# A change to a kernel

A Trainium2 kernel in raw Bass. Each change is traced through the code before it is run; then its result is given, and at the end why.

## The inputs

From the reference program:

~~~python
kernel_name = 'mk_decoder_preln_d4_seqx_r8_71f38a'
~~~

The reference program's inputs, by name, type and shape:

~~~text
x: float32 [32, 64, 128]
ctx_1024: float32 [32, 64, 128]
fside_BxS2_0: float32 [32, 64]
mask_BxS2_ff1: float32 [32, 64]
L0_attn_W: float32 [128, 384]
L0_attn_b: float32 [384]
L0_xattn_ig_kernel: float32 [384, 4]
L0_xattn_ig_bias: float32 [4]
L0_xattn_fg_kernel: float32 [384, 4]
L0_xattn_fg_bias: float32 [4]
L0_xattn_outnorm_weight: float32 [4, 32]
L0_ffn_clip_x: float32 [1]
L0_ffn_clip_down: float32 [1]
L0_ffn_w_gate: float32 [352, 128]
L0_ffn_w_up: float32 [352, 128]
L0_ffn_w_down: float32 [128, 352]
L1_attn_Wq: float32 [128, 128]
L1_attn_bq: float32 [128]
L1_attn_Wk: float32 [128, 128]
L1_attn_bk: float32 [128]
L1_attn_Wv: float32 [128, 128]
L1_attn_bv: float32 [128]
L1_attn_Wo: float32 [128, 128]
L1_attn_bo: float32 [128]
L1_attn_gamma: float32 [16]
L1_xattn_Wq: float32 [128, 128]
L1_xattn_Wk: float32 [128, 32]
L1_xattn_Wv: float32 [128, 32]
L1_xattn_Wo: float32 [128, 128]
L1_xattn_time_bias_weight: float32 []
L1_ffn_ln1_w: float32 [128]
L1_ffn_ln1_b: float32 [128]
L1_ffn_ln2_w: float32 [128]
L1_ffn_ln2_b: float32 [128]
L1_ffn_conv_w: float32 [128, 1, 3]
L1_ffn_attn_w: float32 [128, 384]
L1_ffn_proj_w: float32 [128, 128]
L1_ffn_router_w: float32 [128, 4]
L1_ffn_expert_wv: float32 [4, 128, 1024]
L1_ffn_expert_proj: float32 [4, 512, 128]
L2_attn_W_qkv: float32 [128, 384]
L2_xattn_W: float32 [128, 256]
L2_xattn_b: float32 [128]
L2_ffn_centroids: float32 [8, 128]
L2_ffn_W1: float32 [8, 128, 512]
L2_ffn_b1: float32 [8, 512]
L2_ffn_W2: float32 [8, 512, 128]
L2_ffn_b2: float32 [8, 128]
L3_attn_W_in: float32 [3072, 128]
L3_attn_b_in: float32 [3072]
L3_attn_W_out: float32 [128, 1024]
L3_attn_b_out: float32 [128]
L3_xattn_W_v: float32 [128, 128]
L3_xattn_b_v: float32 [128]
L3_xattn_W_k: float32 [128, 128]
L3_xattn_b_k: float32 [128]
L3_xattn_W_q: float32 [128, 128]
L3_xattn_b_q: float32 [128]
L3_xattn_W_o: float32 [128, 128]
L3_xattn_b_o: float32 [128]
L3_ffn_gate_w: float32 [64, 128]
L3_ffn_gate_b: float32 [64]
L3_ffn_expert_w: float32 [64, 128, 128]
L3_ffn_expert_b: float32 [64, 128]
~~~

## The kernel

This version passes the check below. Parts that the changes do not touch are left out, as marked.

~~~python
from contextlib import ExitStack
import numpy as np
import concourse.bass as bass
from concourse import mybir
from concourse.alu_op_type import AluOpType as ALU
ACT = mybir.ActivationFunctionType
F32 = mybir.dt.float32
BF16 = mybir.dt.bfloat16
I32 = mybir.dt.int32
AX = mybir.AxisListType.X
RMAX = bass.bass_isa.ReduceOp.max
NSEQ, SEQ, D = 32, 64, 128
P = 128
TILES = NSEQ * SEQ // P
TPG = 4
GROUPS = TILES // TPG
BPG = 2 * TPG
TOK = TPG * P
# ... lines 19 to 21 left out
E2, DFF2 = 8, 512
E3 = 64
# ... lines 24 to 41 left out
STEP0 = {"l1x": 0, "l1f": 8, "l3a": 16, "l3x": 24}
D_STEPS, D_SHIFTS = 32, 24
# ... lines 44 to 50 stand in the diff
        out[name] = (at, n)
        at += n
# ... lines 53 to 55 left out
        self.sem, self.per, self.made = sem, per, 0
    def at(self, g, k):
        return g * self.per + (k + 1)
class Own:
    def __init__(self, eng, sig, g):
        self.eng, self.sig, self.g, self.last = eng, sig, g, None
    def did(self, ins, sig=None):
        sig = sig or self.sig
        ins.then_inc(sig.sem, 1)
        self.last = (sig, sig.made)
        sig.made += 1
        return ins
    def sync(self):
        sig, k = self.last
        self.eng.wait_ge(sig.sem, sig.at(self.g, k))
class Banks:
# ... lines 72 to 75 left out
    def claim(self, pe, g, key, reader):
        u = len(self.claims)
        if u >= BANKS:
            before = self.claims[u - BANKS]
            self.wait_read(pe, g, before)
        self.claims.append(key)
        self.slot[key] = u % BANKS
        self.reader[key] = reader
        return self.psum[:, u % BANKS, :]
    def fill(self, key, ins):
        reader = self.reader[key]
        self.read_no[key] = (reader, self.counts[reader])
        self.counts[reader] += 1
        self.fill_no[key] = self.filled.made
        self.filled.made += 1
        ins.then_inc(self.filled.sem, 1)
    def wait_read(self, eng, g, key):
        reader, k = self.read_no[key]
        eng.wait_ge(self.read[reader].sem, self.read[reader].at(g, k))
    def take(self, eng, g, key):
        eng.wait_ge(self.filled.sem, self.filled.at(g, self.fill_no[key]))
        return self.psum[:, self.slot[key], :]
    def done(self, own, key, ins):
        reader, k = self.read_no[key]
        sig = self.read[reader]
        assert sig.made == k, (key, sig.made, k)
        own.did(ins, sig)
def build(nc, io, out, stop=99):
# ... lines 104 to 107 left out
    with ExitStack() as ctx:
# ... lines 109 to 111 left out
        def sig(name, per):
            if name not in sems:
                sems[name] = Signal(ctx.enter_context(nc.semaphore(name)), per)
            assert sems[name].per == per, name
            return sems[name]
# ... lines 117 to 120 left out
        C = {n: consts[:, o:o + k] for n, (o, k) in OC.items()}
# ... lines 122 to 124 left out
        x_all = sb("x_all", [P, TILES, D])
        xg = sb("xg", [P, TPG, D])
        y_g = sb("y_g", [P, TPG, D])
# ... lines 128 to 130 left out
        xnT = sb("xnT", [P, TOK])
        ctxT = sb("ctxT", [P, TOK])
# ... lines 133 to 150 left out
        t_a = sb("t_a", [P, 3, TOK])
# ... lines 152 to 170 left out
        b2sb = sb("b2sb", [E2, D])
        b3sb = sb("b3sb", [E3, D])
# ... lines 173 to 178 left out
        small = sb("small", [P, 8, 64])
# ... lines 180 to 183 left out
        bm3 = sb("bm3", [P, 4])
# ... lines 185 to 187 left out
        g4b, g4c, onehot, pick_f = (a.rearrange("p (j e) -> p j e", j=TPG) for a in
                                    (qT[:, 0:256], qT[:, 256:512], oT[:, 0:256], oT[:, 256:512]))
        picked = pick_f.bitcast(I32)
        gT = kT[0:E3, :]
        mlw = sb("mlw", [P, 10, 16])
        bigD = t_b[:, 0:2, :].rearrange("p a t -> p (a t)").rearrange("p (j n) -> p j n", j=TPG)
        oraw = region_c[:, 2048:2048 + TPG * 132].rearrange("p (j h d) -> p j h d", j=TPG, h=4)
# ... lines 195 to 197 left out
        def banks(phase, uses, act, dve):
            return Banks(sig(phase + "_psum_filled", uses), sig(phase + "_psum_read_by_act", act),
# ... lines 200 to 206 stand in the diff
        def wait_load(eng, name, g=0, n=1):
            eng.wait_ge(loaded(name, n).sem, loaded(name, n).at(g, 16 * n - 1))
        def settle(eng):
            eng.nop(nofuse=True)
# ... lines 211 to 216 left out
        def _(pe):
            ident = C["ident"]
            def mm(o, l, r, start=True, stop=True):
                return nc.tensor.matmul(o, l, r, start=start, stop=stop)
            def tr(o, i):
                n = i.shape[0]
                return nc.tensor.transpose(o, i, ident[0:n, 0:n])
            def tile(ap, j):
                return ap[:, P * j:P * j + P]
# ... lines 226 to 238 left out
            def full(B, g, key, w, rhs, reader):
                b = B.claim(pe, g, key, reader)
                B.fill(key, mm(b[:, :], w, rhs))
            def token_rows(B, g, key, lhs, rhs, n, reader="dve"):
                b = B.claim(pe, g, key, reader)
                for j in range(TPG):
                    ins = mm(b[:, n * j:n * j + n], tile(lhs, j), rhs)
                B.fill(key, ins)
# ... lines 247 to 268 left out
            def single_head(B, g, t, wqkv, n_ln, xn_sig, shift_exp):
# ... lines 270 to 284 left out
                for j in range(TPG):
                    ins = mm(b[:, P * j:P * j + P], probsT[:, 0, P * j:P * j + P], v_tm[:, j, :])
# ... lines 287 to 296 stand in the diff
                        for e in range(2):
# ... lines 298 to 310 stand in the diff
                def w_rows(j):
                    b = A_.claim(pe, g, ("l0x", "w", j), "dve")
                    A_.fill(("l0x", "w", j), mm(b[:, 0:256], C["blockones"], bigD[:, j, :]))
# ... lines 314 to 320 left out
                def outer(j):
# ... lines 322 to 324 left out
                    A_.wait_read(pe, g, ("l0x", "cT", j))
                    for p in range(2):
                        for e in range(2):
                            ins = mm(b[64 * e:64 * e + 64, 66 * p:66 * p + 66],
# ... lines 329 to 336 stand in the diff
                    if j == 0:
                        pe.wait_ge(sig("b_xq", 1).sem, sig("b_xq", 1).at(g, 0))
                    return t_a[:, 1, P * j:P * j + P]
                turn(B_, g, "xiT", src)
                B_.wait_read(pe, g, "xiT")
# ... lines 342 to 353 left out
            def values(g, t, src, w):
                b = D_.claim(pe, g, (t, "v"), "dve")
                for s in range(BPG):
                    for e in range(2):
                        ins = mm(b[64 * e:64 * e + 64, 64 * s:64 * s + 64], seq(src, s), w[:, 64 * e:64 * e + 64])
                D_.fill((t, "v"), ins)
            def mix(g, t, s, pT):
# ... lines 361 to 370 left out
                if i == 3:
                    D_.fill(key, ins)
            def project_out(g, t, w):
                D_.wait_read(pe, g, (t, "o", 1))
# ... lines 375 to 382 stand in the diff
                    r = slice(32 * i, 32 * i + 32)
                    for tt in range(2):
                        for e in range(2):
                            q = 2 * (2 * J + tt) + e
                            ins = mm(b[64 * e:64 * e + 64, 256 * tt:256 * tt + 256], seq(qT, q)[r, :],
                                     mT[r, :, SEQ * q:SEQ * q + SEQ])
                    D_.fill((t, "s", s), ins)
                def probs_turn(s):
                    b = D_.claim(pe, g, (t, "pT", s), "act")
                    pe.wait_ge(sig("d_exp", D_STEPS).sem, sig("d_exp", D_STEPS).at(g, STEP0[t] + s))
                    for p in range(4):
                        ins = tr(b[:, P * p:P * p + P], soft[:, s % 4, P * p:P * p + P])
                    D_.fill((t, "pT", s), ins)
                for i in range(12):
                    if i < 8:
                        scores(i)
                    if 2 <= i < 10:
                        probs_turn(i - 2)
                    if i >= 4:
                        s = i - 4
                        D_.wait_read(pe, g, (t, "pT", s))
                        if s == 0:
                            D_.wait_read(pe, g, (t, "v"))
                        mix(g, t, s, lambda tt, p, e: probsT[:, s % 4, 256 * tt + P * p + 64 * e:256 * tt + P * p + 64 * e + 64])
            with nc.tensor.Fori(0, GROUPS) as g:
# ... lines 408 to 416 left out
                for n in range(10):
# ... lines 418 to 426 left out
                    if n >= 2:
                        s = n - 2
                        D_.wait_read(pe, g, (t, "s", s))
# ... lines 430 to 442 stand in the diff
                CONV = sig("d_conv", 1)
# ... lines 444 to 451 left out
                for i, name in enumerate("qk"):
                    def src(j):
                        if i == 0:
# ... lines 455 to 461 stand in the diff
                D_.wait_read(pe, g, (t, "xnT"))
                token_rows(D_, g, (t, "router"), xnT, C["router"], E1)
# ... lines 464 to 494 left out
                for e in range(E2 + 1):
                    if e < E2:
                        for c in range(4):
                            full(D_, g, (t, "up", e, c), w2a_e[:, e, P * c:P * c + P], xnT[:, :], "act")
# ... lines 499 to 514 stand in the diff
                    t = ("l3a", hh)
# ... lines 516 to 529 left out
                    pe.wait_ge(QK.sem, QK.at(g, 8 * hh + 7))
# ... lines 531 to 543 left out
                    def probs_turn(j):
                        b = D_.claim(pe, g, (t, "pT", j), "act")
                        pe.wait_ge(sig("d_exp", D_STEPS).sem, sig("d_exp", D_STEPS).at(g, STEP0["l3a"] + 4 * hh + 2 * (j // 2) + 1))
# ... lines 547 to 569 left out
                    for j in range(TPG):
                        for c in range(4):
                            ins = mm(b[:, P * j:P * j + P], oT3[:, c, P * j:P * j + P],
# ... lines 573 to 584 stand in the diff
                D_.wait_read(pe, g, (t, "xnT"))
                token_rows(D_, g, (t, "gate"), xnT, C["gate3"], E3)
                wait_load(pe, "exp3", g)
# ... lines 588 to 605 stand in the diff
                if got != want:
                    print("BANKS", got, want)
        @block.scalar
        def _(act):
            def run(own, o, i, f=ACT.Copy, sig_=None, **k):
                own.did(nc.scalar.activation(o, i, f, **k), sig_)
            def evac(B, own, g, key, o, width=512, view=None, rows=slice(0, P), f=ACT.Identity, **k):
                b = B.take(act, g, key)[rows, 0:width]
                B.done(own, key, nc.scalar.activation(o, view(b) if view else b, f, **k))
            def masked(B, own, g, key, bias):
                b = B.take(act, g, key)
                for r in range(4):
                    ins = nc.scalar.activation(mT[:, r, :], b[:, :], ACT.Identity, scale=C["headmask"][:, r:r + 1],
                                               **({"bias": bias[:, r:r + 1]} if bias is not None else {}))
                    if r < 3:
                        own.did(ins)
                B.done(own, key, ins)
# ... lines 623 to 633 left out
            T = sig("setup_tdiff", 2)
            for i in range(2):
                act.wait_ge(T.sem, T.at(0, i))
                run(own, tbias[:, 8 * i:8 * i + 8, :], tbias[:, 8 * i:8 * i + 8, :], ACT.Ln,
                    sig("setup_tlog", 2), bias=1.0)
            with nc.scalar.Fori(0, GROUPS) as g:
                own = Own(act, sig("a_act", 1), g)
# ... lines 641 to 653 stand in the diff
                    run(own, soft[:, j, 0:256], soft[:, j, 0:256], ACT.Exp, DEX)
                def turned(j):
                    evac(A_, own, g, (t, "cT", j), probsT[:, j, 0:256], 256)
# ... lines 657 to 663 left out
            with nc.scalar.Fori(0, GROUPS) as g:
                own = Own(act, sig("b_act", 0), g)
                evac(B_, own, g, "xiT", xiT[:, :], bias=C_negmagic)
                for c in range(NCH0):
                    if c == 0:
                        act.wait_ge(sig("b_scales", 1).sem, 1)
                    evac(B_, own, g, ("gate", c), soft[0:FF0C, c, :], rows=slice(0, FF0C), f=ACT.Silu,
                         scale=wsc[0:FF0C, 8 + c:9 + c])
# ... lines 672 to 675 left out
            def softmax_heads(own, g, t):
                SH, EX = sig("d_shift", D_SHIFTS), sig("d_exp", D_STEPS)
                def exps(s):
                    if t == "l3x":
                        D_.wait_read(act, g, (t, "s", s))
                        run(own, soft[:, s % 4, :], soft[:, s % 4, :], ACT.Exp, EX, scale=SC8)
                    else:
                        act.wait_ge(SH.sem, SH.at(g, STEP0[t] + s))
                        run(own, soft[:, s % 4, :], soft[:, s % 4, :], ACT.Exp, EX)
                def turned(s):
                    evac(D_, own, g, (t, "pT", s), probsT[:, s % 4, :])
                for i in range(10):
                    if i < 8:
                        exps(i)
                    if i >= 2:
                        turned(i - 2)
            with nc.scalar.Fori(0, GROUPS) as g:
                own = Own(act, sig("d_act", D_OWN["act"]), g)
                t = "l1a"
                evac(D_, own, g, (t, "xnT"), xnT[:, :])
                masked(D_, own, g, (t, "q"), bm1)
# ... lines 697 to 705 stand in the diff
                evac(D_, own, g, (t, "xnT"), hpad[:, :, 2:SEQ + 2], view=lambda b: b.rearrange("p (s t) -> p s t", s=BPG),
                     scale=C["ln1w"], bias=C["ln1b"])
                evac(D_, own, g, (t, "q"), qT[:, :], scale=SC8)
# ... lines 709 to 723 left out
                for e in range(E2):
                    if e >= 2:
                        D_.take(act, g, (t, "down", e - 2))
# ... lines 727 to 733 stand in the diff
                    SH, EX = sig("d_shift", D_SHIFTS), sig("d_exp", D_STEPS)
                    def exps(j):
                        act.wait_ge(SH.sem, SH.at(g, STEP0["l3a"] + 4 * hh + j))
# ... lines 737 to 740 left out
                    def o_turned(j):
                        evac(D_, own, g, (t, "oT", j), oT3[:, :, P * j:P * j + P],
                             view=lambda b: b.rearrange("p (c t) -> p c t", c=4))
# ... lines 744 to 752 stand in the diff
                evac(D_, own, g, (t, "xnT"), xnT[:, :])
                evac(D_, own, g, (t, "oneT"), gT[:, :], rows=slice(0, E3))
        @block.vector
        def _(dve):
# ... lines 757 to 783 left out
            def heads(ap, h):
                return ap.rearrange("p (h d) -> p h d", h=h)
            def single_head(B, own, g, t, bv, dst, shift, exp):
# ... lines 787 to 807 left out
                for j in range(TPG):
                    ins = V.scalar_tensor_tensor(dst[:, j, :], b[:, P * j:P * j + P], small[:, 2, j:j + 1], dst[:, j, :],
                                                 ALU.mult, ALU.add)
                    if j < TPG - 1:
# ... lines 812 to 821 stand in the diff
            own.sync()
# ... lines 823 to 844 left out
            for i, w in enumerate((wg_nat, wu_nat)):
                sc = wsc[0:FF0C, 4 * i:4 * i + 4]
# ... lines 847 to 857 left out
            sc = wsc[:, 16:17]
# ... lines 859 to 882 left out
            with V.Fori(0, GROUPS) as g:
                own = Own(dve, sig("a_dve", D_OWN["a"]), g)
                XN = sig("a_xn", 12)
                own.did(V.tensor_copy(xg[:, :, :], x_all[:, bass.ds(g * TPG, TPG), :]))
                own.sync()
                norm(own, g, xg, xn, "a", 0, XN)
# ... lines 889 to 898 stand in the diff
                own.did(V.scalar_tensor_tensor(ml(0), gates[:, :, 4:8], -1.0, gates[:, :, 4:8], ALU.mult, ALU.max), sig("a_absf", 1))
                dve.wait_ge(sig("a_softplus", 1).sem, sig("a_softplus", 1).at(g, 0))
                own.did(V.scalar_tensor_tensor(ml(3), gates[:, :, 4:8], 0.0, ml(2), ALU.min, ALU.subtract), sig("a_logf", 1))
# ... lines 902 to 922 left out
                own.did(V.tensor_tensor(mlw[:, 8, :], mlw[:, 4, :], mlw[:, 6, :], ALU.add), sig("a_maxlog", 1))
# ... lines 924 to 961 stand in the diff
                settle(dve)
                own.did(V.tensor_copy(x_all[:, bass.ds(g * TPG, TPG), :], xg[:, :, :]))
                norm(own, g, xg, xn, "a", 3, XN)
# ... lines 965 to 979 left out
            with V.Fori(0, GROUPS) as g:
# ... lines 981 to 984 left out
                for c in range(NCH0):
                    b = B_.take(dve, g, ("up", c))
                    B_.wait_read(dve, g, ("gate", c))
# ... lines 988 to 1016 left out
            def values(own, g, t, bias):
                b = D_.take(dve, g, (t, "v"))
                for e in range(2):
                    r = slice(64 * e, 64 * e + 64)
                    o = vbd[r, :, :, e, 0:8]
                    i = b[r, :].rearrange("p (s q d) -> p s q d", s=BPG, q=8)
                    if bias is None:
                        ins = V.tensor_copy(o, i)
                    else:
                        ins = V.tensor_tensor(o, i, bc(bias[r, :].rearrange("p (q d) -> p q d", q=8).unsqueeze(1), [64, BPG, 8, 8]), ALU.add)
                    if e == 0:
                        own.did(ins)
                D_.done(own, (t, "v"), ins)
            def head_out(own, g, t, J):
                b = D_.take(dve, g, (t, "o", J))
                o = b[:, 0:288].rearrange("p (h d) -> p h d", h=32)
                dst = heads(o_tm[:, 2 * J:2 * J + 2, :].rearrange("p t d -> p (t d)"), 32)
                f = rs[:, J, :]
                if t == "l1a":
                    if J == 0:
                        dve.wait_ge(sig("decay_ready", 1).sem, 1)
                        own.did(V.tensor_copy(rs[:, :, :].rearrange("p a (t h) -> p (a t) h", t=2), bc(decay[:, :].unsqueeze(1), [P, 4, 16])))
                        own.sync()
                else:
# ... lines 1041 to 1053 stand in the diff
                m_all = bc(m.unsqueeze(3), [P, 2, 4, SEQ])
                if mask is None:
                    own.did(V.tensor_reduce(m, b, AX, ALU.max))
# ... lines 1057 to 1065 left out
            def softmax_heads(own, g, t):
                for i in range(8):
                    if t == "l1x":
                        mask = bc(tbias[:, bass.ds(g * TPG + 2 * (i // 4), 2), :].unsqueeze(2), [P, 2, 4, SEQ])
                    else:
                        mask = causal2 if t == "l1f" else None
                    soft_step(own, g, (t, "s", i), i % 4, soft[:, i % 4, :].rearrange("p (t h k) -> p t h k", t=2, h=4), mask)
                head_out(own, g, t, 0)
                head_out(own, g, t, 1)
            with V.Fori(0, GROUPS) as g:
                own = Own(dve, sig("d_dve", D_OWN["dve"]), g)
                XN = sig("d_xn", 4 * 10)
                own.did(V.tensor_copy(xg[:, :, :], x_all[:, bass.ds(g * TPG, TPG), :]))
                own.sync()
# ... lines 1080 to 1085 stand in the diff
                                                              bc(C["tri01"].unsqueeze(1), [P, 8, SEQ]), ALU.mult))
# ... lines 1087 to 1098 stand in the diff
                norm(own, g, y_g, xn, "d", 3, XN)
                D_.wait_read(dve, g, (t, "xnT"))
# ... lines 1101 to 1107 left out
                for i in range(2):
                    b = D_.take(dve, g, (t, "qk", i))
                    src = heads(b, 64)
                    dst = heads(t_b[:, i, :], 64)
                    tmp = heads(t_a[:, i, :], 64)
                    own.did(V.tensor_tensor(dst, src, bc(C["cos8"].unsqueeze(1), [P, 64, 8]), ALU.mult))
                    own.did(V.tensor_tensor(tmp[:, :, 0:4], src[:, :, 4:8], bc(C["sin8"][:, 0:4].unsqueeze(1), [P, 64, 4]), ALU.mult))
                    D_.done(own, (t, "qk", i), V.tensor_tensor(tmp[:, :, 4:8], src[:, :, 0:4], bc(C["sin8"][:, 4:8].unsqueeze(1), [P, 64, 4]), ALU.mult))
                    own.sync()
# ... lines 1117 to 1123 stand in the diff
                lg = g4[:, :, 0:E1]
                D_.done(own, (t, "router"), V.tensor_copy(lg, heads(b[:, 0:TPG * E1], TPG)))
# ... lines 1126 to 1149 left out
                wait_load(dve, "ctxT_d", g)
                own.did(V.tensor_reduce(small[:, 5, 0:BPG], heads(ctxT[:, :], BPG), AX, ALU.add))
                own.sync()
                own.did(V.tensor_scalar(heads(t_a[:, 0, :], BPG), bc(small[:, 5, 0:BPG].unsqueeze(2), [P, BPG, SEQ]), 1.0 / SEQ,
                                        None, ALU.mult), sig("d_ctxmean", 1))
# ... lines 1155 to 1161 stand in the diff
                D_.done(own, (t, "cent"), V.tensor_scalar(g4[:, :, 0:E2], heads(b[:, 0:TPG * E2], TPG), -1.0, 88.0, ALU.mult, ALU.min))
                own.sync()
                own.did(V.memset(small[:, 6, 0:1], 0.0), sig("d_cent", 1))
# ... lines 1165 to 1184 left out
                own.did(V.reciprocal(small[:, 3, 0:TPG], small[:, 2, 0:TPG]))
                own.sync()
                own.did(V.tensor_tensor(one2, one2, bc(small[:, 3, 0:TPG].unsqueeze(2), [P, TPG, E2]), ALU.mult), sig("d_gates2", 1))
# ... lines 1188 to 1196 stand in the diff
                    for k, names in enumerate((("b3q", "b3qs"), ("b3k", "b3ks"))):
                        for c in range(4):
                            n = 8 * hh + 4 * k + c
# ... lines 1200 to 1208 left out
                    for i in range(4):
                        b = D_.take(dve, g, (t, "v", i))
                        for e in range(2):
                            r = slice(64 * e, 64 * e + 64)
                            bias = C["b3v"][r, 256 * hh:256 * hh + 256].rearrange("p (q d) -> p q d", q=4)
# ... lines 1214 to 1221 left out
                    for j in range(TPG):
                        EX = sig("d_exp", D_STEPS)
                        dve.wait_ge(EX.sem, EX.at(g, STEP0["l3a"] + 4 * hh + 2 * (j // 2) + 1))
                        own.did(V.tensor_reduce(rs[:, j % 2, 0:8], heads(soft[:, j, :], 8), AX, ALU.add))
                        own.sync()
                        own.did(V.reciprocal(rs[:, j % 2, 8:16], rs[:, j % 2, 0:8]))
                        b = D_.take(dve, g, (t, "o", j))
# ... lines 1229 to 1240 stand in the diff
                D_.done(own, (t, "gate"), V.tensor_tensor(g4[:, :, :], heads(b[:, 0:TPG * E3], TPG),
                                                          bc(C["gate3b"].unsqueeze(1), [P, TPG, E3]), ALU.add))
# ... lines 1243 to 1245 left out
                own.did(V.tensor_copy(picked[:, :, :], onehot[:, :, :]), sig("d_pick", 1))
                own.sync()
                dve.wait_ge(sig("d_acc_zero", 1).sem, sig("d_acc_zero", 1).at(g, 0))
                for c in range(E3 // 4):
                    for j in range(TPG):
                        b = D_.take(dve, g, (t, "e", c, j))
                        if c:
                            D_.wait_read(dve, g, (t, "e", c - 1, j))
# ... lines 1254 to 1268 stand in the diff
            G = nc.gpsimd
# ... lines 1270 to 1303 left out
            with G.Fori(0, GROUPS) as g:
# ... lines 1305 to 1314 left out
                for hh in range(2):
                    if hh:
                        D_.take(pool, g, (("l3a", 0), "s", TPG - 1))
                    for k in range(2):
                        for c in range(4):
                            n = 8 * hh + 4 * k + c
                            D_.wait_read(pool, g, (("l3a", hh), "p", k, c, 1))
# ... lines 1322 to 1328 left out
        def _(sp):
            def dma(o, i, name, n=1):
                sp.dma_start(o, i).then_inc(loaded(name, n).sem, 16)
# ... lines 1332 to 1350 left out
            sp.wait_ge(sig("vbd0_blank", 1).sem, 1)
            load_vbd0(0)
            dma(wd[:, :], io["wd"], "wd")
            dma(b2sb[:, :], io["b2"], "b2b3", 2)
            dma(b3sb[:, :], io["b3"], "b2b3", 2)
            with sp.Fori(0, GROUPS) as g:
                A_.take(sp, g, ("l0x", "gates"))
                load_ctxT("ctxT_a", g + 1)
                A_.take(sp, g, ("l0x", "o", TPG - 1))
                load_vbd0(g + 1)
            wait_load(sp, "ctxT_a", GROUPS)
            load_ctxT("ctxT_d", 0)
# ... lines 1363 to 1366 left out
            with sp.Fori(0, GROUPS) as g:
# ... lines 1368 to 1371 left out
                D_.take(sp, g, ("l3x", "v"))
# ... lines 1373 to 1379 stand in the diff
            wait_load(sp, "exp2", GROUPS, 2)
            wait_load(sp, "exp1", GROUPS, 2)
            wait_load(sp, "b2b3", 0, 2)
            wait_load(sp, "out", GROUPS - 1)
# ... lines 1384 to 1412 left out
def kernel(**inputs):
# ... lines 1414 to 1426 left out
        return np.repeat(w.reshape(D, 4, 1, 8), 4, axis=2).reshape(D, D)
# ... lines 1428 to 1464 left out
    ctxT = np.concatenate([flat.T, flat[0:TOK].T], axis=1)
# ... lines 1466 to 1489 left out
~~~

## The check

Each version is built for the chip and then run in the instruction-level simulator with its race detector on. The run must end, and the outputs must be finite and agree with the reference within bounds. A version can fail by a data race, a semaphore race, a deadlock, NaN or inf, wrong values, a read of memory that it has not written, or a refusal by the build. The simulator fills memory that was never written with NaN and refuses most reads of bytes that still belong to an earlier tile.

## Change 1, to the kernel above

~~~diff
--- before.py
+++ after.py
@@ -44,7 +44,7 @@
 SC64 = 64.0 ** -0.5
 N_NORMS = {"a": 4, "d": 11}
 D_BANKS = (324, 115, 209)
-D_OWN = {"a": 50, "act": 12, "dve": 235, "pool": 12}
+D_OWN = {"a": 52, "act": 12, "dve": 234, "pool": 12}
 def offsets(parts):
     at, out = 0, {}
     for name, n in parts:
@@ -200,7 +200,7 @@
                          sig(phase + "_psum_read_by_dve", dve), psum)
         def bc(ap, shape):
             return ap.to_broadcast(shape)
-        S_, A_, B_, C_, D_ = (banks("setup", 9, 0, 9), banks("a", 26, 17, 9), banks("b", 9, 5, 4),
+        S_, A_, B_, C_, D_ = (banks("setup", 9, 0, 9), banks("a", 27, 17, 10), banks("b", 9, 5, 4),
                               banks("c", 1, 0, 1), banks("d", *D_BANKS))
         def loaded(name, n=1):
             return sig("loaded_" + name, 16 * n)
@@ -287,10 +287,12 @@
                 B.fill((t, "o"), ins)
             with nc.tensor.Fori(0, GROUPS) as g:
                 single_head(A_, g, "l0a", C["w0_qkv"], 0, sig("a_xn", 12), sig("a_exp", 1))
+                wait_load(pe, "ctxT_a", g)
+                token_rows(A_, g, ("l0x", "ctx_gates"), ctxT, C["w0_gates"][:, 8:16], 8)
                 norm_turn(A_, g, ("l0x", "xnT"), sig("a_xn", 12), 1)
                 A_.wait_read(pe, g, ("l0x", "xnT"))
-                wait_load(pe, "ctxT_a", g)
-                for h in range(4):
+                token_rows(A_, g, ("l0x", "gates"), xnT, C["w0_gates"][:, 0:8], 8)
+                def head_scores(h):
                     b = A_.claim(pe, g, ("l0x", "qk", h), "act")
                     r = slice(32 * h, 32 * h + 32)
                     for j in range(TPG):
@@ -298,13 +300,7 @@
                             ins = mm(b[64 * e:64 * e + 64, 64 * j:64 * j + 64], seq(xnT, 2 * j + e)[r, :],
                                      seq(ctxT, 2 * j + e)[r, :])
                     A_.fill(("l0x", "qk", h), ins)
-                b = A_.claim(pe, g, ("l0x", "gates"), "dve")
-                for j in range(TPG):
-                    o = b[:, 8 * j:8 * j + 8]
-                    mm(o, tile(xnT, j), C["w0_gates"][:, 0:8], True, False)
-                    mm(o, tile(ctxT, j), C["w0_gates"][:, 8:16], False, False)
-                    ins = mm(o, tile(ctxT, j), C["w0_gates"][:, 16:24], False, True)
-                A_.fill(("l0x", "gates"), ins)
+                head_scores(0); head_scores(1)
                 b = A_.claim(pe, g, ("l0x", "cum"), "dve")
                 pe.wait_ge(sig("a_logf", 1).sem, sig("a_logf", 1).at(g, 0))
                 A_.fill(("l0x", "cum"), mm(b[:, 0:16], C["tri_bd"], mlw[:, 3, :]))
@@ -329,8 +325,9 @@
                                      probsT[:, j, P * p + 64 * e:P * p + 64 * e + 64],
                                      vbd0[:, 2 * j + e, p, :, :])
                     A_.fill(("l0x", "o", j), ins)
+                head_scores(2)
                 pe.wait_ge(sig("a_wdiag", 1).sem, sig("a_wdiag", 1).at(g, 0))
-                w_rows(0); w_rows(1); w_rows(2); w_rows(3)
+                w_rows(0); head_scores(3); w_rows(1); w_rows(2); w_rows(3)
                 cT(0); cT(1); outer(0); cT(2); outer(1); cT(3); outer(2); outer(3)
             with nc.tensor.Fori(0, GROUPS) as g:
                 def src(j):
@@ -375,8 +372,8 @@
                 turn(D_, g, (t, "oT"), lambda j: o_tm[:, j, :])
                 D_.wait_read(pe, g, (t, "oT"))
                 token_rows(D_, g, (t, "out"), oT, w, D)
-            def softmax_heads(g, t, v_src):
-                D_.wait_read(pe, g, (t, "k"))
+            def softmax_heads(g, t, last):
+                D_.wait_read(pe, g, (t, last))
                 def scores(s):
                     J, i = divmod(s, 4)
                     b = D_.claim(pe, g, (t, "s", s), "dve")
@@ -430,13 +427,13 @@
                         mix(g, t, s, lambda tt, p, e: probsT[:, s % 4, P * (2 * tt + e) + 64 * p:P * (2 * tt + e) + 64 * p + 64])
                 project_out(g, t, C["w1o"])
                 t = "l1x"
+                wait_load(pe, "ctxT_d", g)
+                full(D_, g, (t, "k"), C["x1k"], ctxT[:, :], "act")
+                values(g, t, ctxT, C["x1v"])
                 norm_turn(D_, g, (t, "xnT"), XN, 1)
-                wait_load(pe, "ctxT_d", g)
                 D_.wait_read(pe, g, (t, "xnT"))
                 full(D_, g, (t, "q"), C["x1q"], xnT[:, :], "act")
-                full(D_, g, (t, "k"), C["x1k"], ctxT[:, :], "act")
-                values(g, t, ctxT, C["x1v"])
-                softmax_heads(g, t, None)
+                softmax_heads(g, t, "q")
                 project_out(g, t, C["x1o"])
                 t = "l1f"
                 norm_turn(D_, g, (t, "xnT"), XN, 2)
@@ -455,7 +452,7 @@
                             pe.wait_ge(ROPE.sem, ROPE.at(g, j // 2))
                         return t_b[:, j // 2, 256 * (j % 2) + P * i:256 * (j % 2) + P * i + P]
                     turn(D_, g, (t, name), src)
-                softmax_heads(g, t, None)
+                softmax_heads(g, t, "k")
                 project_out(g, t, C["f1o"])
                 t = "l1m"
                 norm_turn(D_, g, (t, "xnT"), XN, 3)
@@ -499,16 +496,18 @@
                     if e >= 1:
                         D_.wait_read(pe, g, (t, "up", e - 1, 3))
                         down(e - 1, w2b_e)
-                b = D_.claim(pe, g, (t, "gT"), "act")
-                pe.wait_ge(sig("d_gates2", 1).sem, sig("d_gates2", 1).at(g, 0))
-                for j in range(TPG):
-                    ins = tr(b[0:E2, P * j:P * j + P], g4c[:, j, 0:E2])
-                D_.fill((t, "gT"), ins)
-                b = D_.claim(pe, g, (t, "bias"), "dve")
-                D_.wait_read(pe, g, (t, "gT"))
-                for j in range(TPG):
-                    ins = mm(b[:, P * j:P * j + P], gT[0:E2, P * j:P * j + P], b2sb[:, :])
-                D_.fill((t, "bias"), ins)
+                    if e == 2:
+                        b = D_.claim(pe, g, (t, "gT"), "act")
+                        pe.wait_ge(sig("d_gates2", 1).sem, sig("d_gates2", 1).at(g, 0))
+                        for j in range(TPG):
+                            ins = tr(b[0:E2, P * j:P * j + P], g4c[:, j, 0:E2])
+                        D_.fill((t, "gT"), ins)
+                    if e == 3:
+                        b = D_.claim(pe, g, (t, "bias"), "dve")
+                        D_.wait_read(pe, g, (t, "gT"))
+                        for j in range(TPG):
+                            ins = mm(b[:, P * j:P * j + P], gT[0:E2, P * j:P * j + P], b2sb[:, :])
+                        D_.fill((t, "bias"), ins)
                 norm_turn(D_, g, ("l3a", "xnT"), XN, 7)
                 D_.wait_read(pe, g, ("l3a", "xnT"))
                 for hh in range(2):
@@ -573,12 +572,12 @@
                                      C["w3o"][:, P * (4 * hh + c):P * (4 * hh + c) + P], c == 0, c == 3)
                     D_.fill((t, "out"), ins)
                 t = "l3x"
+                full(D_, g, (t, "k"), C["x3k"], ctxT[:, :], "act")
+                values(g, t, ctxT, C["x3v"])
                 norm_turn(D_, g, (t, "xnT"), XN, 8)
                 D_.wait_read(pe, g, (t, "xnT"))
                 full(D_, g, (t, "q"), C["x3q"], xnT[:, :], "act")
-                full(D_, g, (t, "k"), C["x3k"], ctxT[:, :], "act")
-                values(g, t, ctxT, C["x3v"])
-                softmax_heads(g, t, None)
+                softmax_heads(g, t, "q")
                 project_out(g, t, C["x3o"])
                 t = "l3m"
                 norm_turn(D_, g, (t, "xnT"), XN, 9)
@@ -588,18 +587,20 @@
                 for c in range(E3 // 4):
                     for j in range(TPG):
                         full(D_, g, (t, "e", c, j), tile(xnT, j), w3_e[:, 512 * c:512 * c + 512], "dve")
-                b = D_.claim(pe, g, (t, "oneT"), "act")
-                PICK = sig("d_pick", 1)
-                pe.wait_ge(PICK.sem, PICK.at(g, 0))
-                settle(pe)
-                for j in range(TPG):
-                    ins = tr(b[0:E3, P * j:P * j + P], onehot[:, j, :])
-                D_.fill((t, "oneT"), ins)
-                b = D_.claim(pe, g, (t, "bias"), "dve")
-                D_.wait_read(pe, g, (t, "oneT"))
-                for j in range(TPG):
-                    ins = mm(b[:, P * j:P * j + P], gT[0:E3, P * j:P * j + P], b3sb[:, :])
-                D_.fill((t, "bias"), ins)
+                    if c == 4:
+                        b = D_.claim(pe, g, (t, "oneT"), "act")
+                        PICK = sig("d_pick", 1)
+                        pe.wait_ge(PICK.sem, PICK.at(g, 0))
+                        settle(pe)
+                        for j in range(TPG):
+                            ins = tr(b[0:E3, P * j:P * j + P], onehot[:, j, :])
+                        D_.fill((t, "oneT"), ins)
+                    if c == 5:
+                        b = D_.claim(pe, g, (t, "bias"), "dve")
+                        D_.wait_read(pe, g, (t, "oneT"))
+                        for j in range(TPG):
+                            ins = mm(b[:, P * j:P * j + P], gT[0:E3, P * j:P * j + P], b3sb[:, :])
+                        D_.fill((t, "bias"), ins)
             for B in (S_, A_, B_, C_, D_):
                 got = (len(B.claims), B.counts["act"], B.counts["dve"])
                 want = (B.filled.per, B.read["act"].per, B.read["dve"].per)
@@ -641,13 +642,13 @@
                 single_head(A_, own, g, "l0a", sig("a_shift", 1), sig("a_exp", 1), C["b0q"], C["b0k"])
                 t = "l0x"
                 evac(A_, own, g, (t, "xnT"), xnT[:, :])
+                act.wait_ge(sig("a_absf", 1).sem, sig("a_absf", 1).at(g, 0))
+                run(own, mlw[:, 1, :], mlw[:, 0, :], ACT.Exp, scale=-1.0)
+                own.sync()
+                run(own, mlw[:, 2, :], mlw[:, 1, :], ACT.Ln, sig("a_softplus", 1), bias=1.0)
                 for h in range(4):
                     evac(A_, own, g, (t, "qk", h), probsT[:, :, 256 + 64 * h:320 + 64 * h], 256,
                          lambda b: b.rearrange("p (j n) -> p j n", j=TPG))
-                act.wait_ge(sig("a_absf", 1).sem, sig("a_absf", 1).at(g, 0))
-                run(own, mlw[:, 1, :], mlw[:, 0, :], ACT.Exp, scale=-1.0)
-                own.sync()
-                run(own, mlw[:, 2, :], mlw[:, 1, :], ACT.Ln, sig("a_softplus", 1), bias=1.0)
                 DSH, DEX = sig("a_dshift", 4), sig("a_dexp", 4)
                 def decay_exp(j):
                     act.wait_ge(DSH.sem, DSH.at(g, j))
@@ -697,9 +698,9 @@
                 evac(D_, own, g, (t, "k"), kT[:, :], bias=C["b1k"])
                 evac(D_, own, g, (t, "oT"), oT[:, :])
                 t = "l1x"
+                masked(D_, own, g, (t, "k"), None)
                 evac(D_, own, g, (t, "xnT"), xnT[:, :])
                 evac(D_, own, g, (t, "q"), qT[:, :], scale=SC8)
-                masked(D_, own, g, (t, "k"), None)
                 softmax_heads(own, g, t)
                 evac(D_, own, g, (t, "oT"), oT[:, :])
                 t = "l1f"
@@ -727,7 +728,8 @@
                     for c in range(4):
                         evac(D_, own, g, (t, "up", e, c), acts[:, e % 2, c, :], f=ACT.Gelu,
                              bias=C["b1g"][:, 4 * e + c:4 * e + c + 1])
-                evac(D_, own, g, (t, "gT"), gT[0:E2, :], rows=slice(0, E2))
+                    if e == 2:
+                        evac(D_, own, g, (t, "gT"), gT[0:E2, :], rows=slice(0, E2))
                 evac(D_, own, g, ("l3a", "xnT"), xnT[:, :])
                 for hh in range(2):
                     t = ("l3a", hh)
@@ -744,9 +746,9 @@
                     exps(0); exps(1); turned(0); exps(2); exps(3); turned(1); turned(2); o_turned(0); turned(3)
                     o_turned(1); o_turned(2); o_turned(3)
                 t = "l3x"
+                masked(D_, own, g, (t, "k"), bm3)
                 evac(D_, own, g, (t, "xnT"), xnT[:, :])
                 evac(D_, own, g, (t, "q"), qT[:, :], bias=C["b3xq"])
-                masked(D_, own, g, (t, "k"), bm3)
                 softmax_heads(own, g, t)
                 evac(D_, own, g, (t, "oT"), oT[:, :])
                 t = "l3m"
@@ -812,10 +814,12 @@
                         own.did(ins)
                 B.done(own, (t, "o"), ins)
                 own.sync()
-            own = Own(dve, sig("setup_dve", 23), 0)
+            own = Own(dve, sig("setup_dve", 24), 0)
             wait_load(dve, "consts")
             wait_load(dve, "wa")
             own.did(V.memset(gm[:, 0:4], 0.0))
+            wg = C["w0_gates"]
+            own.did(V.tensor_tensor(wg[:, 8:16], wg[:, 8:16], wg[:, 16:24], ALU.add))
             own.did(V.tensor_scalar(small[:, 0, 0:TILES], C["mask"], -1.0, 1e9, ALU.add, ALU.mult))
             b = S_.take(dve, 0, "ct")
             S_.done(own, "ct", V.tensor_copy(small[:, 1, 0:TILES], b[:, 0:TILES]))
@@ -889,10 +893,13 @@
                 single_head(A_, own, g, "l0a", C["b0v"], xg, sig("a_shift", 1), sig("a_exp", 1))
                 norm(own, g, xg, xn, "a", 1, XN)
                 t = "l0x"
+                ctx_gates, gates = (small[:, i, 0:32].rearrange("p (j k) -> p j k", j=TPG) for i in (5, 4))
+                b = A_.take(dve, g, (t, "ctx_gates"))
+                A_.done(own, (t, "ctx_gates"), V.tensor_tensor(ctx_gates, b[:, 0:32].rearrange("p (j k) -> p j k", j=TPG),
+                                                               bc(C["gate0b"].unsqueeze(1), [P, TPG, 8]), ALU.add))
                 b = A_.take(dve, g, (t, "gates"))
-                gates = small[:, 4, 0:32].rearrange("p (j k) -> p j k", j=TPG)
-                A_.done(own, (t, "gates"), V.tensor_tensor(gates, b[:, 0:32].rearrange("p (j k) -> p j k", j=TPG),
-                                                           bc(C["gate0b"].unsqueeze(1), [P, TPG, 8]), ALU.add))
+                own.sync()
+                A_.done(own, (t, "gates"), V.tensor_tensor(gates, b[:, 0:32].rearrange("p (j k) -> p j k", j=TPG), ctx_gates, ALU.add))
                 own.sync()
                 def ml(i):
                     return mlw[:, i, :].rearrange("p (j h) -> p j h", j=TPG)
@@ -924,38 +931,37 @@
                 weigh(2); weigh(3)
                 sc = 32.0 ** -0.5
                 A_.wait_read(dve, g, (t, "o", 3))
-                own.did(V.scalar_tensor_tensor(ml(7), oraw[:, :, :, 32], -1.0, oraw[:, :, :, 32], ALU.mult, ALU.max))
-                dve.wait_ge(sig("a_expmax", 1).sem, sig("a_expmax", 1).at(g, 0))
-                own.sync()
-                own.did(V.scalar_tensor_tensor(mlw[:, 7, :], mlw[:, 7, :], sc, mlw[:, 9, :], ALU.mult, ALU.max))
-                own.sync()
-                own.did(V.tensor_scalar(mlw[:, 7, :], mlw[:, 7, :], 1e-6, None, ALU.add))
-                own.sync()
-                own.did(V.reciprocal(mlw[:, 7, :], mlw[:, 7, :]))
-                own.sync()
-                own.did(V.tensor_scalar(mlw[:, 7, :], mlw[:, 7, :], sc, None, ALU.mult))
-                own.sync()
                 h = heads(t_a[:, 0, :], 16)
                 sq = heads(t_a[:, 1, :], 16)
+                o16 = oraw[:, :, :, 0:32].rearrange("p j h d -> p (j h) d")
                 def per_head(i):
                     return bc(mlw[:, i, :].unsqueeze(2), [P, 16, 32])
-                own.did(V.tensor_tensor(h, oraw[:, :, :, 0:32].rearrange("p j h d -> p (j h) d"), per_head(7), ALU.mult))
-                own.sync()
-                own.did(V.tensor_reduce(mlw[:, 6, :], h, AX, ALU.add))
-                own.sync()
+                own.did(V.scalar_tensor_tensor(ml(7), oraw[:, :, :, 32], -1.0, oraw[:, :, :, 32], ALU.mult, ALU.max))
+                own.did(V.tensor_reduce(mlw[:, 6, :], o16, AX, ALU.add))
+                dve.wait_ge(sig("a_expmax", 1).sem, sig("a_expmax", 1).at(g, 0))
+                own.sync()
+                own.did(V.scalar_tensor_tensor(mlw[:, 7, :], mlw[:, 7, :], sc, mlw[:, 9, :], ALU.mult, ALU.max))
                 own.did(V.tensor_scalar(mlw[:, 6, :], mlw[:, 6, :], 1.0 / 32.0, None, ALU.mult))
                 own.sync()
-                own.did(V.tensor_tensor(h, h, per_head(6), ALU.subtract))
-                own.sync()
+                own.did(V.tensor_scalar(mlw[:, 7, :], mlw[:, 7, :], 1e-6, None, ALU.add))
+                own.did(V.tensor_tensor(h, o16, per_head(6), ALU.subtract))
+                own.sync()
+                own.did(V.reciprocal(mlw[:, 7, :], mlw[:, 7, :]))
                 own.did(V.tensor_tensor(sq, h, h, ALU.mult))
                 own.sync()
+                own.did(V.tensor_scalar(mlw[:, 7, :], mlw[:, 7, :], sc, None, ALU.mult))
                 own.did(V.tensor_reduce(mlw[:, 8, :], sq, AX, ALU.add))
                 own.sync()
-                own.did(V.tensor_scalar(mlw[:, 8, :], mlw[:, 8, :], 1.0 / 32.0, 1e-6, ALU.mult, ALU.add), sig("a_var", N_NORMS["a"]))
+                own.did(V.tensor_tensor(mlw[:, 6, :], mlw[:, 7, :], mlw[:, 7, :], ALU.mult))
+                own.sync()
+                own.did(V.scalar_tensor_tensor(mlw[:, 8, :], mlw[:, 8, :], 1.0 / 32.0, mlw[:, 6, :], ALU.mult, ALU.mult))
+                own.sync()
+                own.did(V.tensor_scalar(mlw[:, 8, :], mlw[:, 8, :], 1e-6, None, ALU.add), sig("a_var", N_NORMS["a"]))
+                own.did(V.tensor_tensor(heads(t_a[:, 0, :], 4), heads(t_a[:, 0, :], 4), bc(C["onw"].unsqueeze(1), [P, TPG, D]), ALU.mult))
                 dve.wait_ge(sig("a_rstd", N_NORMS["a"]).sem, sig("a_rstd", N_NORMS["a"]).at(g, 2))
-                own.did(V.tensor_tensor(h, h, per_head(0), ALU.mult))
-                own.sync()
-                own.did(V.tensor_tensor(heads(t_a[:, 0, :], 4), heads(t_a[:, 0, :], 4), bc(C["onw"].unsqueeze(1), [P, TPG, D]), ALU.mult))
+                own.did(V.tensor_tensor(mlw[:, 7, :], mlw[:, 7, :], mlw[:, 0, :], ALU.mult))
+                own.sync()
+                own.did(V.tensor_tensor(h, h, per_head(7), ALU.mult))
                 own.sync()
                 own.did(V.tensor_tensor(xg[:, :, :], xg[:, :, :], heads(t_a[:, 0, :], 4), ALU.add))
                 own.sync()
@@ -1041,13 +1047,13 @@
                     own.did(V.reciprocal(f, o[:, :, 8]))
                     own.sync()
                 D_.done(own, (t, "o", J), V.tensor_tensor(dst, o[:, :, 0:8], bc(f.unsqueeze(2), [P, 32, 8]), ALU.mult))
-            def add_out(own, g, key, dst, bias):
+            def add_out(own, g, key, dst):
                 b = D_.take(dve, g, key)
                 D_.done(own, key, V.tensor_tensor(dst[:, :, :], dst[:, :, :], heads(b, TPG), ALU.add))
                 own.sync()
-                if bias is not None:
-                    own.did(V.tensor_tensor(dst[:, :, :], dst[:, :, :], bc(bias.unsqueeze(1), [P, TPG, D]), ALU.add))
-                    own.sync()
+            def add_bias(own, dst, bias):
+                own.did(V.tensor_tensor(dst[:, :, :], dst[:, :, :], bc(bias.unsqueeze(1), [P, TPG, D]), ALU.add))
+                own.sync()
             def soft_step(own, g, key, slot, s, mask):
                 b = D_.take(dve, g, key).rearrange("p (t h k) -> p t h k", t=2, h=4)
                 m = mx[:, slot, :].rearrange("p (t h) -> p t h", t=2)
@@ -1080,6 +1086,7 @@
                 t = "l1a"
                 norm(own, g, xg, xn, "d", 0, XN)
                 values(own, g, t, C["b1v"])
+                add_bias(own, xg, C["b1o"])
                 for n in range(8):
                     b = D_.take(dve, g, (t, "s", n))
                     D_.done(own, (t, "s", n), V.tensor_tensor(heads(probsT[:, n % 4, :], 8), heads(b, 8),
@@ -1087,12 +1094,12 @@
                     if n == 5:
                         head_out(own, g, t, 0)
                 head_out(own, g, t, 1)
-                add_out(own, g, (t, "out"), xg, C["b1o"])
+                add_out(own, g, (t, "out"), xg)
                 t = "l1x"
                 norm(own, g, xg, xn, "d", 1, XN)
                 values(own, g, t, None)
                 softmax_heads(own, g, t)
-                add_out(own, g, (t, "out"), xg, None)
+                add_out(own, g, (t, "out"), xg)
                 t = "l1f"
                 norm(own, g, xg, y_g, "d", 2, None)
                 own.sync()
@@ -1117,7 +1124,7 @@
                     own.did(V.tensor_tensor(dst, dst, tmp, ALU.add), sig("d_rope8", 2))
                 values(own, g, t, None)
                 softmax_heads(own, g, t)
-                add_out(own, g, (t, "out"), y_g, None)
+                add_out(own, g, (t, "out"), y_g)
                 t = "l1m"
                 norm(own, g, y_g, xn, "d", 4, XN)
                 b = D_.take(dve, g, (t, "router"))
@@ -1155,7 +1162,8 @@
                 norm(own, g, xg, xn, "d", 5, XN)
                 single_head(D_, own, g, "l2a", None, xg, sig("d_shift2", 1), sig("d_exp2", 1))
                 norm(own, g, xg, xn, "d", 6, XN)
-                add_out(own, g, ("l2x", "out"), xg, C["x2bias"])
+                add_bias(own, xg, C["x2bias"])
+                add_out(own, g, ("l2x", "out"), xg)
                 t = "l2m"
                 norm(own, g, xg, xn, "d", 7, XN)
                 b = D_.take(dve, g, (t, "cent"))
@@ -1188,9 +1196,12 @@
                 own.sync()
                 for e in range(E2):
                     combine(e, xg, g4c)
-                own.sync()
-                add_out(own, g, (t, "bias"), xg, None)
+                    if e == 2:
+                        own.sync()
+                        add_out(own, g, (t, "bias"), xg)
+                own.sync()
                 norm(own, g, xg, xn, "d", 8, XN)
+                add_bias(own, xg, C["b3o"])
                 QK = sig("d_rope64", 16)
                 for hh in range(2):
                     t = ("l3a", hh)
@@ -1229,12 +1240,13 @@
                         own.sync()
                         D_.done(own, (t, "o", j), V.tensor_tensor(heads(o3[:, j, :], 8), heads(b, 8),
                                                                   bc(rs[:, j % 2, 8:16].unsqueeze(2), [P, 8, 64]), ALU.mult))
-                    add_out(own, g, (t, "out"), xg, C["b3o"] if hh else None)
+                    add_out(own, g, (t, "out"), xg)
                 t = "l3x"
                 norm(own, g, xg, xn, "d", 9, XN)
                 values(own, g, t, C["b3xv"])
+                add_bias(own, xg, C["b3xo"])
                 softmax_heads(own, g, t)
-                add_out(own, g, (t, "out"), xg, C["b3xo"])
+                add_out(own, g, (t, "out"), xg)
                 t = "l3m"
                 norm(own, g, xg, xn, "d", 10, XN)
                 b = D_.take(dve, g, (t, "gate"))
@@ -1254,15 +1266,14 @@
                         settle(dve)
                         D_.done(own, (t, "e", c, j), V.copy_predicated(
                             heads(soft[:, j, :], 4), bc(picked[:, j, 4 * c:4 * c + 4].unsqueeze(2), [P, 4, D]), heads(b, 4)))
+                    if c == 5:
+                        add_out(own, g, (t, "bias"), xg)
                 own.sync()
                 acc = heads(t_a[:, 0, :], TPG)
                 for j in range(TPG):
                     own.did(V.tensor_reduce(acc[:, j, :], soft[:, j, :].rearrange("p (a d) -> p d a", a=4), AX, ALU.add))
                 own.sync()
-                own.did(V.tensor_tensor(acc, acc, xg[:, :, :], ALU.add))
-                b = D_.take(dve, g, (t, "bias"))
-                own.sync()
-                D_.done(own, (t, "bias"), V.tensor_tensor(x_all[:, bass.ds(g * TPG, TPG), :], heads(b, TPG), acc, ALU.add))
+                own.did(V.tensor_tensor(x_all[:, bass.ds(g * TPG, TPG), :], xg[:, :, :], acc, ALU.add), sig("d_x_done", 1))
                 own.sync()
         @block.gpsimd
         def _(pool):
@@ -1373,7 +1384,7 @@
                 load_ctxT("ctxT_d", g + 1)
                 D_.take(sp, g, ("l3m", "e", E3 // 4 - 1, TPG - 1))
                 load_exp1()
-                D_.wait_read(sp, g, ("l3m", "bias"))
+                sp.wait_ge(sig("d_x_done", 1).sem, sig("d_x_done", 1).at(g, 0))
                 dma(x_out[:, bass.ds(g * TPG, TPG), :], x_all[:, bass.ds(g * TPG, TPG), :], "out")
             wait_load(sp, "vbd0", GROUPS, 4)
             wait_load(sp, "ctxT_d", GROUPS)
~~~

### Trace

1. Hunks in the diff's order.
- `D_OWN`: "a" 50 to 52, "dve" 235 to 234.
- `banks("a", ...)`: 26/17/9 to 27/17/10.
- PE phase a: new `ctx_gates` fill; `gates` moves ahead of the scores; the scores become `head_scores(h)`, with 0 and 1 before `cum`, 2 before the `a_wdiag` wait, and 3 after `w_rows(0)`.
- PE phase d: l1x and l3x issue `k` and `v` before `norm_turn`; `softmax_heads` takes the key to wait on; the l2m `gT`/`bias` fills move to e == 2 and e == 3; the l3m `oneT`/`bias` fills move to c == 4 and c == 5.
- ACT: softplus precedes the four `qk` evacuations; `masked` k precedes `xnT`; `gT` is evacuated at e == 2.
- DVE setup: `wg[:, 8:16] += wg[:, 16:24]`, and `setup_dve` goes 23 to 24.
- DVE phase a: `ctx_gates` in `small[:, 5]`; the head norm is rewritten on `mlw` rows 6, 7, 8 and `t_a`.
- DVE phase d: `add_bias` is split off and moved; the bias additions run inside the expert loops; the final store signals `d_x_done`.
- SP: the output DMA waits on `d_x_done`.

2. Does 52 hold? The old head norm made 11 default increments before `a_var` (absolute value, maximum, 1e-6, reciprocal, scale, h, reduce, 1/32, subtract, square, reduce) and 2 after it, which is 13. The new one makes 12 before (absolute value, reduce, maximum, 1/32, 1e-6, subtract, reciprocal, square, scale, reduce, f squared, variance scale) and 3 after, which is 15. 50 + 2 = 52. For "dve", each bias addition keeps one increment and only the removed `acc + xg` goes: 234. Setup gains one: 24. All agree.

3. Phase a banks. The l0x part holds ctx_gates, xnT, gates, qk 4, cum, w 4, cT 4 and o 4, which is 20, leaving 7 for l0a, total 27. One new "dve" reader takes 9 to 10. DVE reads ctx_gates, then gates, in fill order. For ACT, qk0..qk3 are all filled before any cT. The `sig.made == k` assertion holds.

4. Can PE and ACT block each other in phase a? With l0a as claims 0 to 6, ctx_gates is 7, xnT 8, gates 9, qk0 10, qk1 11, cum 12, qk2 13, w0 14, qk3 15, w1 16, w2 17, w3 18. With eight banks, w3 waits for the read of qk0. ACT reads qk0 after softplus, which needs `a_absf`, which DVE gives after gates at claim 9. gates needs no later PE work, and `cum` waits on `a_logf`, which needs softplus only. No cycle appears in the printed lines. The DVE lines between `a_logf` and `a_maxlog` are left out.

5. Is the summed gate weight ordered before PE uses it? The setup add signals `setup_dve`, later syncs on that count cover it, and PE's first ctx_gates follows the `a_xn` waits of `single_head`, which DVE raises only after setup. Both old products had the same left operand `ctxT`, so the sum gives the same value. `ctx_gates` is written to `small[:, 5, 0:32]`, and `own.sync()` stands before the gates add that reads it. This closes.

6. Head norm algebra: h0 = o - mean(o), f = mlw7, variance = f*f*sum(h0*h0)/32 + 1e-6, result = h0*onw*f*rstd. That equals the old form. Between writing and reading `mlw[:, 6, :]` as f squared there is a sync, and `per_head(6)` was consumed before an earlier sync. `h` is multiplied by onw, then the sync after the `mlw[:, 7]` product covers both by count. The reduce into `mlw[:, 6, :]` now precedes the `a_expmax` wait; the printed reader of row 6 is DVE's own `a_maxlog` add, earlier in its queue, and DVE's wait for the read of `("l0x", "o", 3)` stands between.

7. Who reads `ctxT` in phase a, and what lets it be overwritten? Readers on PE in new order: ctx_gates, then `head_scores(0)` to `head_scores(3)` through `seq(ctxT, 2 * j + e)[r, :]`. `ctxT` is one buffer, `sb("ctxT", [P, TOK])`. The writer is SP, whose lines the diff leaves alone:
`A_.take(sp, g, ("l0x", "gates"))`
`load_ctxT("ctxT_a", g + 1)`.
`take` waits for `filled.at(g, fill_no)` of the gates key.

8. Values for that wait. Before the change, with 26 fills, l0a took 0 to 6, xnT 7, qk0..qk3 8 to 11, gates 12. SP waited for 26g + 13, which covers all four scores. Now ctx_gates is 7, xnT 8, gates 9, so SP waits for 27g + 10. The fills of qk0, qk1, qk2 and qk3 bring the semaphore to 27g + 11, +12, +14 and +16. At 27g + 10 none of them need have finished. For g = 0, SP passes at 10 while PE still has to issue `head_scores(0)`; for a middle group, g = 1, it passes at 37 with qk0 at 38; the last, g = 3, passes at 91 with qk0 at 92.

9. Does anything else hold the load back? Could the previous SP wait do it? In group g that is `o` of group g - 1, which is earlier. `head_scores(2)` and `head_scores(3)` come even later: qk3 stands behind `a_wdiag`, after DVE has worked through softplus, logf and cum. PE's `wait_load(pe, "ctxT_a", g)` precedes ctx_gates and concerns the load for g, not g + 1. The body of `load_ctxT` is left out, but its call carries only a load name and a group index, and the SP gate in view is the gates fill. The DMA page of the Trainium skill says that a DMA does not itself wait on semaphores; the issuing sequencer waits before dispatch. So the DMA write of `ctxT` for g + 1 and PE's reads for g are unordered. Bytes shared: partitions 0 to 127, all 512 columns.

10. Phase d's counterpart: `D_.take(sp, g, ("l3x", "v"))` gates the next `ctxT_d`. k is filled before v and both are the last `ctxT` reads there, so this one stays sound. The moved k for l1x writes `mT` only after its fill, which comes behind l1a's scores on PE's in-order matmuls.

11. Expert loops. PE fills down 0, 1, then gT after down(1) at e = 2, then down 2 and bias at e = 3. DVE reads down 0, 1, 2, then bias: same order. ACT evacuates the ups of e = 2, then gT: same order. In l3m, PE fills e(4, j), oneT, e(5, j), bias; DVE reads e(5, j), then bias. `d_pick` is raised before the first e read, so PE's wait at c == 4 is met. `d_x_done` is attached to the final `x_all` store, and SP waits for g + 1, so the output DMA is ordered.

12. Weighing. Counts, bank order, algebra and the moved biases close. One fault stands: SP's wait on `("l0x", "gates")` no longer covers the `ctxT` reads of the four score fills, because gates was moved ahead of them. It is missing an order on every schedule, in the first group already, whatever the timing. Wrong values could follow from it, but the race detector should meet the unordered DMA write against the PE reads first. Forecast: a data race on `ctxT` in phase a.

Verdict before the run: it fails with a data race (chance of passing: 4 in 100).

### Result

The version failed with a data race.

~~~text
RaceCondition: Single-core race (core 0)
WRITE(ctxT) without proper synchronization with prior op READ(ctxT) which is PE instruction #53, but this WRITE is only synchronized with PE instructions through #52. The current op is SDMA packets on HWDGE queue of SP (qSPDynamicHW) engines 0,1,2,3,4,5,6,7,8,9,10,11,12,13,14,15 (#13 on engine 0).
Prior Instruction I-176 :  PE Matmult wait:S[a_psum_read_by_act]>=R[PE_tmp_113] out=[dt.float32@psum_set+1024:[[4096, 64], [1, 64]]] in=[dt.float32@ctxT_set:[[512, 32], [1, 64]], dt.float32@xnT_set:[[512, 32], [1, 64]]] start_tensor_calc=True stop_tensor_calc=True tile_size=(32, 64) tile_position=(0, 0) 
Current Instruction I-6763 :  SP DMACopy out=[dt.float32@ctxT_set:[[512, 128], [1, 512]], R64[SP_bcreg0_lo:SP_bcreg0_hi]] in=[dt.float32@ctxT_dram_set:R[SP_tmp_6761][[2560, 128], [1, 512]], R64[SP_bcreg0_lo:SP_bcreg0_hi]] queue=qSPDynamicHW mode=Copy oob_is_err=True cce_op=AluOpType.bypass single_packet=False ant_dge_precooked=True  update:S[loaded_ctxT_a]+=16
~~~

## Trying a fix

Steps 7 to 9 found this: PE #53 writes `psum_set+1024`, bank 2, the slot of qk0 (claim 10), while SP's `ctxT` load is ordered only through #52. The load must wait for the last reader, qk3, whose fill count covers all earlier ones.

~~~diff
--- before.py
+++ after.py
@@ -1366,5 +1366,5 @@
             dma(b3sb[:, :], io["b3"], "b2b3", 2)
             with sp.Fori(0, GROUPS) as g:
-                A_.take(sp, g, ("l0x", "gates"))
+                A_.take(sp, g, ("l0x", "qk", 3))
                 load_ctxT("ctxT_a", g + 1)
                 A_.take(sp, g, ("l0x", "o", TPG - 1))
~~~

SP now waits for 27g + 16, behind the ctx_gates products and all four score fills, so every printed `ctxT` read of the group precedes the load. No fill or reader count changes, and qk3 needs nothing from the next load, so no cycle arises. What remains is a second fault hidden by this early stop, such as a moved bias addition that rewrites `xg` behind a norm, or a gate in a left-out line. Chance of passing: 85 in 100.

The patched version failed with a data race.

~~~text
RaceCondition: Single-core race (core 0)
WRITE(xg) without proper synchronization with prior op READ(xg) which is DVE instruction #685, but this WRITE is only synchronized with DVE instructions through #684.
Prior Instruction I-5140 : DVE TensorScalarPtr wait:S[d_rstd]>=R[DVE_tmp_5137] out=[dt.float32@xn_set:[[512, 128], [1, 128]]] in=[dt.float32@xg_set:[[512, 128], [1, 128]], dt.float32@mv_set:[[8, 128], [1, 1]], dt.float32@rstd_set:[[4, 128], [1, 1]]] op0=AluOpType.subtract reverse0=False op1=AluOpType.mult reverse1=False apply_transpose=False is_tensor_scalar_addr=False is_scalar_tensor_tensor=False is_tensor_tensor_scan=False negate_second_output=False  update:S[d_xn]++1
[cut]
~~~

### A second try, on top of the first

The first fault is gone; another one that it hid now shows. The cut message sets a write of `xg` against DVE #685, a norm's read of `xg` for the first tile that increments `d_xn`; the write is ordered only through #684. The writer's line is cut off. It is likely the new `add_bias`, which follows norms 6 and 8 directly and rewrites `xg` in place without a wait. Before the change the bias came after `add_out` and its `own.sync()`. The same helper follows norms 0 and 9 with only `values` between; in l3x these come from `ctxT`, so taking them does not wait for the norm. A repair can make the addition wait for DVE's last counted instruction. An `own.sync()` at the head of `add_bias` mends all four calls at once.

~~~diff
--- before.py
+++ after.py
@@ -1053,4 +1053,5 @@
                 own.sync()
             def add_bias(own, dst, bias):
+                own.sync()
                 own.did(V.tensor_tensor(dst[:, :, :], dst[:, :, :], bc(bias.unsqueeze(1), [P, TPG, D]), ALU.add))
                 own.sync()
~~~

After norms 6 and 8 the wait likely names the last `d_xn` increment, after `values` its last bank read; either count covers every earlier `xg` read on DVE. A wait adds no increment, so 234 stays, and it names only work DVE has already issued, so it cannot deadlock. The left-out norm body must record its last instruction through `own.did`. A further hidden fault later in phase d remains possible. Chance of passing: 84 in 100.

The patched version passed the check.

The pass confirms both hunks: the load now waits for qk3, and with that hunk in place a run without the `own.sync()` failed, so both are needed. The patch cures both faults and keeps the change. That `norm` records its last instruction through `own.did` was guessed from left-out lines. After `values` in l1a the wait may be more than needed; this was not tested alone, and the patched version was not run on a chip.

## Why change 1 failed

The rule comes from the code and the runs: a buffer's DMA refill must be ordered after every compute instruction that reads it. Before the change `gates` was fill 12, behind score fills 8 to 11, so SP's wait for 26g + 13 covered every `ctxT` read.

The second fault has the same shape on one engine. The check does not take DVE's queue order as enough between a read and a later write in place: the writer needs a wait that counts the reader or work ordered after it, or an explicit drain. Before the change `add_out` stood between the norm and the bias, with a take from PE in front and its own `own.sync()` behind. That the unordered writer was `add_bias` is borne out by the pass, which changed nothing else. No run here shows that a chip would meet this second fault: the same-engine hazard that the Trainium skill (VectorE: DVE Perf Modes) gives as measured is a read after a write, and this is a write after a read.

On a chip the first fault would do harm too (not run). `head_scores(3)` comes much later, behind `a_wdiag`, and no semaphore in the printed lines holds the DMA until then, so scores could use the next group's context.

The trace in hindsight. The forecast was right, by the real cause, but the trace stopped one fault short. Steps 7 and 8 decided it: one `ctxT`, and an SP wait that can pass before the score fills. Step 3's count of 27 fills holds.

Step 12's "the moved biases close" and "One fault stands" are false: with the load mended, the next run failed on `xg`. Step 1 lists `add_bias` as split off and moved, yet no step asks what orders its write after the norm's reads.

Steps 5, 9 and 10 rested partly on left-out lines: `single_head`, `load_ctxT` and part of phase d. The patched version's pass supports steps 4 and 11 on deadlock.

To carry over. When a matmul group is moved earlier or split in an in-order PE stream, list every wait on another queue that uses its fill as a stand-in for "buffer free", and recount whether all readers of that buffer still come before it. When an in-place addition is moved, find the wait that now orders its write after the last reads of its tile, on the same engine too.
